# A change to a kernel

A Trainium2 kernel in raw Bass. Each change is traced through the code before it is run; then its result is given, and at the end why.

## The inputs

From the reference program:

~~~python
kernel_name = 'mk_conv_seq_d2_conv_nhwc128_r2_6e53fd'
~~~

The reference program's inputs, by name, type and shape:

~~~text
x: float32 [1, 256, 256, 64]
L0_conv_mask: float32 [1, 256, 256]
L0_conv_ln_w: float32 [64]
L0_conv_ln_b: float32 [64]
L0_conv_W_ap: float32 [64, 64]
L0_conv_b_ap: float32 [64]
L0_conv_W_ag: float32 [64, 64]
L0_conv_b_ag: float32 [64]
L0_conv_W_bp: float32 [64, 64]
L0_conv_b_bp: float32 [64]
L0_conv_W_bg: float32 [64, 64]
L0_conv_b_bg: float32 [64]
L0_conv_W_z: float32 [64, 64]
L0_conv_b_z: float32 [64]
L1_conv_ln1_w: float32 [64]
L1_conv_ln1_b: float32 [64]
L1_conv_left1: float32 [64, 64]
L1_conv_left2: float32 [64, 64]
L1_conv_right1: float32 [64, 64]
L1_conv_right2: float32 [64, 64]
L1_conv_ln2_w: float32 [64]
L1_conv_ln2_b: float32 [64]
L1_conv_out_w: float32 [64, 64]
L1_conv_gate: float32 [64, 64]
~~~

## The kernel

This version passes the check below. Parts that the changes do not touch are left out, as marked.

~~~python
from contextlib import ExitStack
import concourse.bass as bass
from concourse import mybir
F32 = mybir.dt.float32
BF16 = mybir.dt.bfloat16
ALU = mybir.AluOpType
ACT = mybir.ActivationFunctionType
P = 128
C = 64
N = 256
HALVES = N // P
EPS = 1e-5
ROOT_C = C ** 0.5
GUESS = float(0x5f375a86 - (1 << 30) - (1 << 22))
ROOT_FACTOR = 1.5 * ROOT_C
I32 = mybir.dt.int32
COLS = 8
STEPS = P // COLS
GRP = 16
GROUPS = P // GRP
CHUNKS = HALVES * GROUPS
CG = 8
GROUPS_C = C // CG
RING = 4
START = 4
def after(n):
    return START + 1 + n
QUADRANTS = [("z", 0, 0), ("z", 1, 0), ("z", 0, 1), ("z", 1, 1),
             ("x", 0, 0), ("x", 1, 0), ("x", 1, 1), ("x", 0, 1),
             ("p", 1, 1), ("p", 1, 0), ("p", 0, 0), ("p", 0, 1)]
X_BASE, P_BASE, LAST_BASE, M_END = 4 * STEPS, 8 * STEPS, 11 * STEPS, 12 * STEPS
def step(m):
    kind, rh, ch = QUADRANTS[m // STEPS]
    return kind, rh, ch, COLS * (m % STEPS)
def chunk_of(k):
    gens = [(0, "rhs", "col", 0), (0, "lhs", "row", 0), (0, "lhs", "row", 1), (0, "rhs", "col", 1)]
    if k < 4 * CHUNKS:
        layer, op, kind, half = gens[k // CHUNKS]
        i = k % CHUNKS
    elif k < 6 * CHUNKS:
        layer, op, kind, half = 1, ("lhs", "rhs")[k % 2], "row", 1
        i = (k - 4 * CHUNKS) // 2
    else:
        layer, op, kind, half = 1, ("rhs", "lhs")[k // CHUNKS - 6], "row", 0
        i = k % CHUNKS
    return layer, op, kind, half, i % GROUPS, i // GROUPS
DIRECT = CHUNKS
K_END = 8 * CHUNKS
LOAD_OF = {}
for _k in range(DIRECT, K_END):
    if _k < 4 * CHUNKS:
        LOAD_OF[_k] = _k
    elif _k < 6 * CHUNKS:
        LOAD_OF[_k] = 4 * CHUNKS + (_k - 4 * CHUNKS) // 2
    else:
        LOAD_OF[_k] = _k - CHUNKS
FIRST_OF = {}
LAST_OF = {_k: _k for _k in range(DIRECT)}
for _k in range(DIRECT, K_END):
    FIRST_OF.setdefault(LOAD_OF[_k], _k)
    LAST_OF[LOAD_OF[_k]] = _k
NEEDS = [2 * CHUNKS, 3 * CHUNKS, 4 * CHUNKS, 4 * CHUNKS, 6 * CHUNKS, 7 * CHUNKS, 8 * CHUNKS, 8 * CHUNKS]
RESTORED = {3: "lhs", 7: "rhs"}
UNITS = 2 * GROUPS_C
Z_LAGS = dict(load=-2, stats=0, centre=2, norm=2, high=2, low=3, turn_x=3, xt=4,
              col=4, store=5, project=4, gates=5, make=6)
X_LAGS = dict(turn=0, turn_out=0, mix=1, load=1, add=2, keep=3, stats=3, centre=5,
              norm=5, high=5, low=6, turn_x=7, xt=7, store=8, project=0, gates=0, make=1)
P_LAGS = dict(stats=-3, centre=-1, norm=0, turn=0, turn_out=1, mix=1, spread=-2,
              gate=0, gate_out=2, scale=2, load=2, residual=3, store=4, gate_load=-4, project=0, gates=1, make=1)
LATE_Z_LAGS = dict(Z_LAGS, turn_x=4, xt=5, col=5, store=6)
LAGS = {
    "z": Z_LAGS,
    "last z": LATE_Z_LAGS,
    "z in contraction": LATE_Z_LAGS,
    "second half": dict(LATE_Z_LAGS, project=0, gates=0, make=1, load=-4),
    "x with chunks": X_LAGS,
    "x alone": dict(X_LAGS, load=0, add=1, keep=2, stats=2, centre=4, norm=4, high=4,
# ... lines 79 to 85 left out
def schedule():
    ticks = []
    def tick(phase, m=None, halves=(), unit=None, spill=None):
        ticks.append((phase, m, tuple(halves), unit, spill))
    def contraction(q, steps={}, spills={}):
        for u in range(UNITS):
            tick("z in contraction", steps.get(u), unit=(q, u), spill=spills.get(u))
# ... lines 93 to 128 left out
Z_LATE = 56
OTHERS_AT = 7
TICKS = schedule()
T_END = len(TICKS)
def due_stages():
    steps, halves, of_half = {}, {}, {}
    for t, (phase, m, hs, _, _) in enumerate(TICKS):
        for stage, lag in LAGS.get(phase, {}).items():
            if stage in ("project", "gates", "make"):
                for h in hs:
                    halves.setdefault((stage, t + lag), []).append(h)
                    of_half[(stage, h)] = t + lag
            elif m is not None:
                steps.setdefault((stage, t + lag), []).append(m)
                of_half[(stage, "step", m)] = t + lag
    return steps, halves, of_half
DUE_STEPS, DUE_HALVES, TICK_OF = due_stages()
def due(stage, t, kinds="zxp"):
    return [m for m in DUE_STEPS.get((stage, t), []) if step(m)[0] in kinds]
def due_halves(stage, t):
    return DUE_HALVES.get((stage, t), [])
def unit_at(t):
    return TICKS[t][3] if 0 <= t < T_END else None
MASK_FIRST, FIRST_MASKS = 22, 3 * C // 4
def first_mask_at(t, on_pool):
    n = t - MASK_FIRST
    return n if 0 <= n < FIRST_MASKS and (n % 2 == 0) == on_pool else None
VECTOR_MASKS = {0: ("lhs", 1, 2), 1: ("lhs", 0, 2), 2: ("rhs", 0, 2)}
EARLY = range(DIRECT + GROUPS, DIRECT + GROUPS + 6)
def ring_before(n):
    return n - 8 if n in (DIRECT + 14, DIRECT + 15) else n - 2
def ring_uses(n):
    return (n - DIRECT) // 2 + 1 - (3 if n >= DIRECT + 14 else 0)
def load_tick(n):
    layer, _, kind, half, group, other = chunk_of(FIRST_OF[n])
    last = 2 * STEPS + STEPS - 1 if n in EARLY else 0
    if kind == "row":
        last = STEPS * (QUADRANTS.index(("z" if layer == 0 else "x", half, other)) + 1) - 1
    else:
        last = X_BASE - 1
    stored = TICK_OF[("store", "step", last)]
    if n in EARLY:
        return stored + (n - EARLY[0]) // 2
    free = TICK_OF[("project", 2 * LAST_OF[ring_before(n)] + 1)]
    return max(stored, free)
LOADS_AT = {}
for _n in sorted(FIRST_OF):
    LOADS_AT.setdefault(load_tick(_n), []).append(_n)
def count_groups():
    groups, before = 0, {}
    for _, _, halves, unit, _ in TICKS:
        for h in halves:
            before[h] = groups
        if unit and unit[1] % 2:
            groups += 1
    return before
GROUPS_BEFORE = count_groups()
def first_after_contraction(h):
    return GROUPS_BEFORE[h] != GROUPS_BEFORE.get(h - 2, 0)
def centre_on_pool(m):
    return m < P_BASE
def triangle_layers(nc, x, mask, ln_w, ln_b, W_ap, b_ap, W_ag, b_ag, W_bp, b_bp, W_bg, b_bg,
# ... lines 191 to 193 left out
    xt_dram = [nc.dram_tensor(f"xt{n}", [HALVES, P, GROUPS, N, GRP], BF16).ap() for n in range(2)]
    xcol_dram = nc.dram_tensor("xcol", [HALVES, P, P, P], BF16).ap()
    x1_dram = nc.dram_tensor("x1", [N, N, C], F32).ap()
    spill_dram = [nc.dram_tensor(f"spill{n}", [P, HALVES, C, P], F32).ap() for n in range(2)]
    with ExitStack() as ctx:
        def sb(name, shape, dt=F32):
            return ctx.enter_context(nc.sbuf_tensor(name, shape, dt))
        def sem(name):
            return ctx.enter_context(nc.semaphore(name))
        operand = {"lhs": sb("lhs", [P, HALVES, C, P]), "rhs": sb("rhs", [P, HALVES, C, P])}
# ... lines 204 to 209 left out
        mask_kj, mask_ki = masks[:, 0], masks[:, 1]
        xin = sb("xin", [P, RING, COLS, C])
        xc = sb("xc", [P, 2, COLS, C])
        split = sb("split", [P, 2, COLS, 2, C], BF16)
        gt = split[:, :, :, :, :].bitcast(F32).rearrange("p b t a c -> p b t (a c)")
        xt = sb("xt", [P, 2, GROUPS, GRP, GRP], BF16)
# ... lines 216 to 219 left out
        stats = sb("stats", [P, 4, COLS, 3])
        rstd = sb("rstd", [P, 2, 2, COLS])
        minus_var, guess, term = (sb(name, [P, 2, COLS]) for name in ("minus_var", "guess", "term"))
# ... lines 223 to 231 left out
        banks = [ctx.enter_context(nc.psum_tensor(f"bank{n}", [P, 2, 512], F32)) for n in range(2)]
        ps_t = ctx.enter_context(nc.psum_tensor("ps_t", [P, COLS // 2, P], F32))
        ps_w = ctx.enter_context(nc.psum_tensor("ps_w", [P, COLS, C], F32))
        ps_x = ctx.enter_context(nc.psum_tensor("ps_x", [P, 2, COLS, P], BF16))
        ps_g = [ps_x[:, n].bitcast(F32).rearrange("p t c -> p (t c)").rearrange(
            "p (t c) -> p t c", c=C) for n in range(2)]
        first_loaded, loaded = sem("first_loaded"), sem("loaded")
# ... lines 239 to 242 left out
        x_landed = [sem(f"x_landed{n}") for n in range(RING)]
        x_stored = [sem(f"x_stored{n}") for n in range(RING)]
        chunk_landed = [sem(f"chunk_landed{n}") for n in range(2)]
        early_landed = [sem(f"early_landed{n}") for n in range(len(EARLY))]
        gchunk_landed = [sem(f"gchunk_landed{n}") for n in range(2)]
        gate_spread = sem("gate_spread")
        xt_stored = [sem(f"xt_stored{n}") for n in range(2)]
        col_done = sem("col_done")
        col_stored = [sem(f"col_stored{n}") for n in range(4)]
        spilled = [[sem(f"spilled{n}{kh}") for kh in range(HALVES)] for n in range(2)]
        restored = [sem(f"restored{n}") for n in range(2)]
        stats_done, newton, rooted = sem("stats_done"), sem("newton"), sem("rooted")
        centred_v, centred_p = sem("centred_v"), sem("centred_p")
        normed, high_done, low_done = sem("normed"), sem("high_done"), sem("low_done")
        x_turned, xt_done = sem("x_turned"), sem("xt_done")
        projected, gated, made = sem("projected"), sem("gated"), sem("made")
        masked_p, masked_d, masked_v = sem("masked_p"), sem("masked_d"), sem("masked_v")
        contracted, quad_done = sem("contracted"), sem("quad_done")
        turned, turned_out = sem("turned"), sem("turned_out")
        mixed, added = sem("mixed"), sem("added")
        gate_mm, gate_sig, scaled, summed = (sem("gate_mm"), sem("gate_sig"), sem("scaled"),
                                             sem("summed"))
        def centred_by(m):
            return (centred_p, after(m)) if m < P_BASE else (centred_v, after(m - P_BASE))
        scratch = quad[:, :, :].rearrange("p j c -> p (j c)")
        at = [0]
        def temp(rows, width):
            at[0] += width
            assert at[0] <= 6144
            return scratch[0:rows, at[0] - width:at[0]]
        staged = [scratch[:, 6144 + 512 * n:6144 + 512 * (n + 1)].bitcast(BF16) for n in range(4)]
        sig_staged = [sig[:, n].rearrange("p c t -> p (c t)").bitcast(BF16) for n in range(2)]
        SIG_STAGED = Z_LATE
        def col_buffer(m):
            if m < 2 * STEPS:
                return chunk[:, (m // 2) % 2, P * COLS * (m % 2):P * COLS * (m % 2 + 1)]
            if m < SIG_STAGED:
                return staged[m % 4]
            return sig_staged[m % 2]
# ... lines 282 to 299 left out
        PAIRED = X_BASE + 2 * STEPS + 1
        opair_2 = masks[:, 0].rearrange("p h n -> p (h n)").rearrange("p (n k) -> p n k", k=P)
        def opair_of(m):
            return opair_2 if PAIRED <= m < P_BASE and m % 2 else opair[:, :, :]
        def pairs_of_buffers(m):
            return 2 if PAIRED <= m < P_BASE else 1
        def gchunk_of(w):
            return gchunk if w < CHUNKS else chunk[:, w % 2]
        def column(v):
            return v.rearrange("(c a) -> c a", a=1)
        def row(v):
            return v.rearrange("(a c) -> a c", a=1)
        def set_loads(n):
            dst, wg, wv, bg, bv, layer = sets[n]
            todo = [(raw[n][:, 0:C], wg)]
            if wv is not None:
                todo.append((raw[n][:, C:2 * C], wv))
            if bg is not None:
                todo += [(bias_row[n][:, 0:C], row(bg)), (bias_row[n][:, C:2 * C], row(bv))]
            return todo
        def norm_loads(n):
            w, b = ((ln_w, ln_b), (ln1_w, ln1_b))[n]
            return [(norm_w[n], column(w)), (norm_b[n], column(b))]
        FIRST_SET, OTHER_SETS = 1, (0, 2, 3, 4)
# ... lines 324 to 332 left out
        FIRST_LOADED = 16 * len(first_loads)
        LOADED = 16 * (len(loads) + len(act_loads) + len(loads_diag))
        def by_group(columns):
            return columns.rearrange("p (g j r) -> p j g r", g=GROUPS, r=GRP)
        def by_vector(columns):
            return columns.rearrange("p (j g r) -> p j g r", g=GROUPS, r=GRP)
        block = ctx.enter_context(nc.Block())
        @block.sync
        def _(sp):
            for s in x_stored:
                sp.sem_inc(s, 16)
            def load_x(m):
                kind, rh, ch, c0 = step(m)
                sp.wait_ge(*centred_by(m - RING))
                if m - RING >= X_BASE:
                    sp.wait_ge(x_stored[m % RING], 16 * ((m - RING - X_BASE) // RING + 2))
                if m == P_BASE:
                    for n in range(RING):
                        sp.wait_ge(x_stored[n], 16 * (4 * STEPS // RING + 1))
                src = x1_dram if kind == "p" else x3
                sp.dma_start(xin[:, m % RING], src[rh * P:(rh + 1) * P, ch * P + c0:ch * P + c0 + COLS, :]
                             ).then_inc(x_landed[m % RING], 16)
# ... lines 355 to 375 left out
            def load_gate(m):
                _, rh, ch, c0 = step(m)
                w = (m - P_BASE) // 2
                if w == 0:
                    for b in range(2):
                        sp.wait_ge(xt_stored[b], 16 * 32)
                if w == CHUNKS:
                    sp.wait_ge(projected, after(2 * K_END - 1))
                sp.wait_ge(gate_spread, after(w - 1 if w < CHUNKS else w - 2))
                sp.dma_start(gchunk_of(w).rearrange("p (g j r) -> p g j r", g=GROUPS, r=GRP),
                             xt_dram[1][rh, :, :, ch * P + c0:ch * P + c0 + GRP, :]
                             ).then_inc(gchunk_landed[w % 2], 16)
            def store_x(m):
                _, rh, ch, c0 = step(m)
                sp.wait_ge(added, after(m - X_BASE))
                sp.dma_start(x1_dram[rh * P:(rh + 1) * P, ch * P + c0:ch * P + c0 + COLS, :],
                             xin[:, m % RING]).then_inc(x_stored[m % RING], 16)
            def store_xt(m):
                kind, rh, ch, c0 = step(m)
                pair = m // 2
                sp.wait_ge(xt_done, after(m))
                sp.dma_start(xt_dram[kind == "x"][rh, :, :, ch * P + c0 - COLS:ch * P + c0 + COLS, :],
                             xt[:, pair % 2]).then_inc(xt_stored[pair % 2], 16)
            def store_cols(m):
                _, rh, _, c0 = step(m)
                sp.wait_ge(col_done, after(m))
                sp.dma_start(xcol_dram[rh, :, c0:c0 + COLS, :],
                             col_buffer(m).rearrange("p (j r) -> p j r", r=P)
                             ).then_inc(col_stored[m % 4], 16)
            def store_out(m):
                _, rh, ch, c0 = step(m)
                sp.wait_ge(summed, after(m - P_BASE))
                sp.dma_start(out3[rh * P:(rh + 1) * P, ch * P + c0:ch * P + c0 + COLS, :],
                             xin[:, m % RING]).then_inc(x_stored[m % RING], 16)
            def spill(layer, kh, part):
                if layer == 0:
                    if kh == 0:
                        sp.wait_ge(masked_p, C // 4 + C // 32 * (part + 1))
                        sp.wait_ge(masked_d, C // 4 + C // 32 * (part + 1))
                    else:
                        sp.wait_ge(masked_v, UNITS // 4 * (part + 1))
                else:
                    sp.wait_ge(made, after(2 * (NEEDS[4] - (0 if kh else CHUNKS)) - 1))
                cs = slice(C // 4 * part, C // 4 * (part + 1))
                sp.dma_start(spill_dram[layer][:, kh, cs, :],
                             operand["lhs" if layer == 0 else "rhs"][:, kh, cs, :]
                             ).then_inc(spilled[layer][kh], 16)
            def restore(layer, group):
                q = 2 if layer == 0 else 6
                if group == 0:
                    for kh in range(HALVES):
                        sp.wait_ge(spilled[layer][kh], 16 * 4)
                sp.wait_ge(contracted, after(GROUPS_C * q + group))
                cs = slice(CG * group, CG * (group + 1))
                sp.dma_start(operand["lhs" if layer == 0 else "rhs"][:, :, cs, :],
                             spill_dram[layer][:, :, cs, :]).then_inc(restored[layer], 16)
# ... lines 432 to 440 left out
            for t in range(T_END):
# ... lines 442 to 459 left out
                    spill(*TICKS[t][4])
                unit = unit_at(t)
                if unit and unit[0] in (2, 6) and unit[1] % 2:
                    restore(0 if unit[0] == 2 else 1, unit[1] // 2)
            for n in range(RING):
                sp.wait_ge(x_stored[n], 16 * (1 + 8 * STEPS // RING))
        @block.gpsimd
        def _(pool):
            g = nc.gpsimd
            for s in (centred_p, summed, normed):
                pool.sem_inc(s, START)
            g.memset(ident[:, :], 0.0).then_inc(idents, 1)
            for n in range(2):
                last = g.memset(w_out[n][:, :], 0.0)
            last.then_inc(zeroed, 1)
            g.memset(ones_b[:, :], 1.0).then_inc(idents, 1)
            pool.wait_ge(idents, 2)
            g.affine_select(out=ident[:, :], in_=ident[:, :], compare_op=ALU.not_equal, fill=1.0,
                            base=0, pattern=[[-1, P]], channel_multiplier=1).then_inc(idents, 1)
            def mask_operand(n):
                kh, c = n // (C // 4) % 2, 4 * (n % (C // 4))
                op, table = ("rhs", mask_kj) if n < 2 * C // 4 else ("lhs", mask_ki)
                if n == 0:
                    pool.wait_ge(ready, 2)
                if c == 0:
                    pool.wait_ge(made, after(CHUNKS * (n // (C // 4) + 1) - 1))
                part = operand[op][:, kh, c:c + 4, :]
                g.tensor_tensor(part, part, table[:, kh, 0:P].unsqueeze(1).broadcast_to([P, 4, P]),
                                ALU.mult).then_inc(masked_p, 1)
            def centre(m):
                h = m % 2
                pool.wait_ge(stats_done, after(m))
                pool.wait_ge(low_done, after(m - 2))
                g.tensor_tensor(xc[:, h, :, 1:], xin[:, m % RING, :, 1:],
                                stats[:, m % 4, :, 1:2].broadcast_to([P, COLS, C - 1]),
                                ALU.subtract).then_inc(centred_p, 1)
            def normalise(m):
                h, lo = m % 2, 0 if m >= P_BASE else 1
                pool.wait_ge(*centred_by(m))
                pool.wait_ge(rooted, after(m // 2))
                g.tensor_tensor(xc[:, h, :, lo:], xc[:, h, :, lo:],
                                rstd[:, m // 2 % 2, h].unsqueeze(2).broadcast_to([P, COLS, C - lo]),
                                ALU.mult).then_inc(normed, 1)
            def add_residual(m):
                pool.wait_ge(scaled, after(m - P_BASE))
                pool.wait_ge(x_landed[m % RING], 16 * (m // RING + 1))
                g.tensor_tensor(xin[:, m % RING], xin[:, m % RING], gt[:, m % 2], ALU.add
                                ).then_inc(summed, 1)
            for t in range(T_END):
                for m in due("centre", t, "zx"):
                    centre(m)
                for m in due("norm", t):
                    normalise(m)
                for m in due("residual", t):
                    add_residual(m)
                if first_mask_at(t, True) is not None:
                    mask_operand(first_mask_at(t, True))
        @block.scalar
        def _(act):
            a = nc.scalar
            for s in (high_done, xt_done, col_done, gated, quad_done, turned_out, gate_sig,
                      gate_spread):
                act.sem_inc(s, START)
            for dst, src in act_loads:
                act.dma_start(dst, src).then_inc(loaded, 16)
            act.wait_ge(idents, 3)
            def gates(h):
                s = h % 2
                act.wait_ge(projected, after(h))
                act.wait_ge(made, after(h - 2))
                if h in (64, 65):
                    act.wait_ge(col_stored[s], 16 * STEPS // 2)
                    act.wait_ge(col_stored[s + 2], 16 * STEPS // 2)
                v = banks[s][:, :, :].rearrange("p b (t c) -> p c (b t)", c=2 * C)
                a.activation(sig[:, s], v[:, 0:C, :], ACT.Sigmoid).then_inc(gated, 1)
            def high(m):
                h = m % 2
                act.wait_ge(normed, after(m))
                act.wait_ge(x_turned, after(m - 2))
                a.activation(split[:, h, :, 0, 1:], xc[:, h, :, 1:], ACT.Copy
                             ).then_inc(high_done, 1)
            def turn_out(m):
                o = m - X_BASE
                act.wait_ge(turned, after(o))
                act.wait_ge(mixed, after(o - pairs_of_buffers(m)))
                if m == PAIRED:
                    act.wait_ge(masked_v, 3 * UNITS)
                if m < P_BASE:
                    a.activation(opair_of(m), ps_t[:, :, :], ACT.Copy).then_inc(turned_out, 1)
                else:
                    a.activation(opair_of(m), ps_t[:, :, :], ACT.Identity, scale=ln2[:, 0:1],
                                 bias=ln2[:, 1:2]).then_inc(turned_out, 1)
            def xt_out(m):
                h, pair = m % 2, m // 2
                act.wait_ge(x_turned, after(m))
                if pair >= 2:
                    act.wait_ge(xt_stored[pair % 2], 16 * (pair // 2))
                a.activation(xt[:, pair % 2, :, COLS * h:COLS * (h + 1), :].rearrange("p g j r -> p j g r"),
                             ps_x[:, h].rearrange("p j (g r) -> p j g r", r=GRP), ACT.Copy
                             ).then_inc(xt_done, 1)
            def col_out(m):
                act.wait_ge(x_turned, after(m))
                if m < 2 * STEPS:
                    act.wait_ge(projected, after(m - 4))
                elif m < SIG_STAGED:
                    if m == 2 * STEPS:
                        act.wait_ge(ready, 2)
                    if m - 4 >= 2 * STEPS:
                        act.wait_ge(col_stored[m % 4], 16 * ((m - 4 - 2 * STEPS) // 4 + 1))
                else:
                    act.wait_ge(made, after(2 * NEEDS[0] - 1))
                    if m - 2 >= SIG_STAGED:
                        act.wait_ge(col_stored[(m - 2) % 4], 16 * ((m - 2 - 2 * STEPS) // 4 + 1))
                a.activation(col_buffer(m).rearrange("p (j r) -> p j r", r=P), ps_x[:, m % 2], ACT.Copy
                             ).then_inc(col_done, 1)
            def gate_out(m):
                n, h = m - P_BASE, m % 2
                act.wait_ge(gate_mm, after(n))
                act.wait_ge(summed, after(n - 2))
                if n < 2:
                    act.wait_ge(x_turned, after(P_BASE - 1))
                a.activation(gt[:, h], ps_g[h], ACT.Sigmoid).then_inc(gate_sig, 1)
            def spread_gate(m):
                w = (m - P_BASE) // 2
                act.wait_ge(gchunk_landed[w % 2], 16 * (w // 2 + 1))
                act.wait_ge(gate_mm, after(2 * w - 3))
                if w == 1:
                    act.wait_ge(mixed, after(4 * STEPS - 1))
                a.activation(by_vector(gspread[w % 2]), by_group(gchunk_of(w)), ACT.Copy).then_inc(gate_spread, 1)
            def fill_quadrant(e):
                q, n = e // GROUPS_C, e % GROUPS_C
                if e == 0:
                    for b in range(4):
                        act.wait_ge(col_stored[b], 16 * (SIG_STAGED - 2 * STEPS) // 4)
                if q in (5, 6) and n == 0:
                    act.wait_ge(*centred_by(P_BASE + (q - 4) * STEPS - 1))
                act.wait_ge(contracted, after(e))
                dst = last_quad[:, :, n] if q == 7 else quad[:, :, n * CG:(n + 1) * CG]
                a.activation(dst, banks[n % 2][:, :, :].rearrange("p b (c j) -> p j (b c)", j=P),
                             ACT.Copy).then_inc(quad_done, 1)
            for t in range(T_END):
# ... lines 601 to 609 left out
                for h in due_halves("gates", t):
                    gates(h)
                for m in due("high", t):
                    high(m)
                for m in due("turn_out", t):
                    turn_out(m)
                for m in due("spread", t):
                    if m % 2 == 0:
                        spread_gate(m)
        @block.vector
        def _(dve):
            v = nc.vector
            for s in (stats_done, rooted, centred_v, low_done, made, added, scaled):
                dve.sem_inc(s, START)
            chain = [0]
            def link(ins):
                chain[0] += 1
                ins.then_inc(prep_v, 1)
                dve.wait_ge(prep_v, chain[0])
            for h in range(2):
                v.memset(split[:, h, :, 0, 0:1], 1.0)
                v.memset(split[:, h, :, 1, 0:1], 0.0)
            dve.wait_ge(idents, 3)
            v.tensor_copy(ident_b[:, :], ident[:, :]).then_inc(basics, 1)
            def prepare_first():
                v.memset(fold, 0.0)
                link(v.memset(put_bias[0], 0.0))
                for h in range(2):
                    last = v.tensor_scalar(fold[:, h * C + 1:(h + 1) * C], ident[0:C, 1:C], ROOT_FACTOR, None,
                                           ALU.mult)
                link(last)
                for h in range(2):
                    v.memset(fold[0:1, h * C + 1:(h + 1) * C], -ROOT_FACTOR)
                dve.wait_ge(first_loaded, FIRST_LOADED)
                v.tensor_copy(put_bias[0][:, 0:1], norm_b[0])
                link(v.tensor_scalar(scaled_w[FIRST_SET], raw[FIRST_SET], norm_w[0], None, ALU.mult))
            def keep_first():
                w = sets[FIRST_SET][0]
                dve.wait_ge(prep_pe, 1)
                link(v.tensor_copy(w[:, 0, :], prep_ps[FIRST_SET]))
                v.tensor_tensor(w[:, 1, :], prep_ps[FIRST_SET], w[:, 0, :], ALU.subtract).then_inc(ready, 1)
            def prepare_others():
                v.memset(put_bias[1], 0.0)
                link(v.memset(bz_rows[:, :], 0.0))
                dve.wait_ge(loaded, LOADED)
                v.tensor_copy(put_bias[1][:, 0:1], norm_b[1])
                for n in OTHER_SETS:
                    last = v.tensor_scalar(scaled_w[n], raw[n], norm_w[sets[n][5]], None, ALU.mult)
                link(last)
            def prepare_bias():
                link(v.tensor_copy(bz_part[0], bz))
                link(v.tensor_tensor(bz_rest[0], bz, bz_part[0], ALU.subtract))
                link(v.tensor_copy(bz_part[1], bz_rest[0]))
                link(v.tensor_tensor(bz_rest[1], bz_rest[0], bz_part[1], ALU.subtract))
                link(v.tensor_copy(bz_part[2], bz_rest[1]))
                for n in range(3):
                    v.tensor_copy(bz_rows[32 * n:32 * n + 1, :], bz_part[n][32 * n:32 * n + 1, :])
# ... lines 667 to 679 left out
            def make(h):
                layer, op, kind, half, group, other = chunk_of(h // 2)
                s = h % 2
                if first_after_contraction(h):
                    dve.wait_ge(contracted, after(GROUPS_BEFORE[h] - 1))
                if h // 2 == 2 * CHUNKS:
                    dve.wait_ge(spilled[0][0], 16 * 4)
                if h // 2 == 2 * CHUNKS + GROUPS:
                    dve.wait_ge(spilled[0][1], 16 * 4)
                if h // 2 == 6 * CHUNKS:
                    dve.wait_ge(spilled[1][0], 16 * 4)
                if h // 2 == 6 * CHUNKS + GROUPS:
                    dve.wait_ge(spilled[1][1], 16 * 4)
                dve.wait_ge(gated, after(h))
                dst = operand[op][:, other, :, GRP * group + COLS * s:GRP * group + COLS * (s + 1)]
                ps = banks[s][:, :, :].rearrange("p b (t c) -> p c (b t)", c=2 * C)
                v.tensor_tensor(dst, ps[:, C:2 * C, :], sig[:, s], ALU.mult).then_inc(made, 1)
            def mask_operand(n):
                kh, c = n // (C // 4) % 2, 4 * (n % (C // 4))
                op, table = ("rhs", mask_kj) if n < 2 * C // 4 else ("lhs", mask_ki)
                if c == 4:
                    dve.wait_ge(made, after(CHUNKS * (n // (C // 4) + 1) - 1))
                part = operand[op][:, kh, c:c + 4, :]
                v.tensor_tensor(part, part, table[:, kh, 0:P].unsqueeze(1).broadcast_to([P, 4, P]),
                                ALU.mult).then_inc(masked_d, 1)
            def mask_unit(q, u):
                op, low_kh, high_kh = VECTOR_MASKS[q]
                table, half = (mask_ki, P * (q == 1)) if op == "lhs" else (mask_kj, P)
                dve.wait_ge(made, after(2 * NEEDS[q] - 1))
                part = operand[op][:, low_kh:high_kh, CG // 2 * u:CG // 2 * (u + 1), :]
                v.tensor_tensor(part, part, table[:, low_kh:high_kh, half:half + P].unsqueeze(2).broadcast_to(
                    [P, high_kh - low_kh, CG // 2, P]), ALU.mult).then_inc(masked_v, 1)
            def statistics(m):
                kind, _, _, c0 = step(m)
                dve.wait_ge(*centred_by(m - 4))
                dve.wait_ge(rooted, after(m // 2 - 2))
                if kind == "z":
                    dve.wait_ge(x_landed[m % RING], 16 * (m // RING + 1))
                if kind == "x":
                    dve.wait_ge(added, after(m - X_BASE))
                if kind == "p":
                    dve.wait_ge(quad_done, after(GROUPS_C * (5 + (m - P_BASE) // STEPS) - 1))
                for c in range(0, COLS, 2):
# ... lines 723 to 729 left out
                    if c == COLS - 2:
                        last.then_inc(stats_done, 1)
                    root_in_gap()
            unfinished = []
            def root(pair, n):
                before = 8 * pair
                if n == 0:
                    dve.wait_ge(rooted, after(pair - 1))
                    dve.wait_ge(stats_done, after(2 * pair + 1))
                    v.tensor_scalar(minus_var[:, :, :], stats[:, 2 * (pair % 2):2 * (pair % 2) + 2, :, 2],
                                    C * EPS, -0.5, ALU.add, ALU.mult).then_inc(newton, 1)
                if n == 1:
                    dve.wait_ge(newton, before + 1)
                    v.tensor_scalar(guess[:, :, :].bitcast(I32), minus_var[:, :, :].bitcast(I32),
                                    -0.5, GUESS, ALU.mult, ALU.add).then_inc(newton, 1)
                if n in (2, 6):
                    dve.wait_ge(newton, before + n)
                    v.tensor_tensor(term[:, :, :], guess[:, :, :], guess[:, :, :], ALU.mult).then_inc(newton, 1)
                if n == 3:
                    dve.wait_ge(newton, before + 3)
                    v.tensor_tensor(term[:, :, :], term[:, :, :], minus_var[:, :, :], ALU.mult).then_inc(newton, 1)
                if n == 4:
                    dve.wait_ge(newton, before + 4)
                    v.scalar_tensor_tensor(term[:, :, :], term[:, :, :], 5 / 3, term[:, :, :], ALU.add, ALU.mult
                                           ).then_inc(newton, 1)
                if n == 5:
                    dve.wait_ge(newton, before + 5)
                    v.scalar_tensor_tensor(guess[:, :, :], term[:, :, :], 1.25, guess[:, :, :], ALU.add, ALU.mult
                                           ).then_inc(newton, 1)
                if n == 7:
                    dve.wait_ge(newton, before + 7)
                    v.scalar_tensor_tensor(term[:, :, :], term[:, :, :], 2.25, minus_var[:, :, :], ALU.mult, ALU.mult
                                           ).then_inc(newton, 1)
                if n == 8:
                    dve.wait_ge(newton, before + 8)
                    dve.wait_ge(normed, after(2 * pair - 3))
                    v.scalar_tensor_tensor(rstd[:, pair % 2], term[:, :, :], 1.5, guess[:, :, :], ALU.add, ALU.mult
                                           ).then_inc(rooted, 1)
            def root_in_gap():
                if unfinished:
                    pair, n = unfinished.pop()
                    root(pair, n)
                    if n < 8:
                        unfinished.append((pair, n + 1))
            def add(m):
                dve.wait_ge(mixed, after(m - X_BASE))
                dve.wait_ge(x_landed[m % RING], 16 * (m // RING + 1))
                v.tensor_tensor(xin[:, m % RING], xin[:, m % RING], ps_w[:, :, :], ALU.add
                                ).then_inc(added, 1)
            def centre(m):
                h, c0 = m % 2, step(m)[3]
                if m - 2 >= P_BASE:
                    dve.wait_ge(turned, after(m - X_BASE - 2))
                else:
                    dve.wait_ge(low_done, after(m - 2))
                dve.wait_ge(stats_done, after(m))
                mean = stats[:, m % 4, :, 1:2]
                if m >= LAST_BASE:
                    v.tensor_tensor(xc[:, h].rearrange("p t (g c) -> p t g c", c=CG), last_quad[:, c0:c0 + COLS],
                                    mean.unsqueeze(3).broadcast_to([P, COLS, GROUPS_C, CG]),
                                    ALU.subtract).then_inc(centred_v, 1)
                else:
                    v.tensor_tensor(xc[:, h], quad[:, c0:c0 + COLS, :], mean.broadcast_to([P, COLS, C]),
                                    ALU.subtract).then_inc(centred_v, 1)
            def low(m):
                h = m % 2
                dve.wait_ge(high_done, after(m))
                v.tensor_tensor(split[:, h, :, 1, 1:], xc[:, h, :, 1:], split[:, h, :, 0, 1:],
                                ALU.subtract).then_inc(low_done, 1)
            def scale(m):
                n, h = m - P_BASE, m % 2
                dve.wait_ge(gate_sig, after(n))
                dve.wait_ge(mixed, after(m - X_BASE))
                v.tensor_tensor(gt[:, h], ps_w[:, :, :], gt[:, h], ALU.mult).then_inc(scaled, 1)
            for t in range(T_END):
                halves = due_halves("make", t)
                begun_earlier = list(unfinished)
                root_in_gap()
                for m in due("stats", t):
                    statistics(m)
                for m in due("stats", t):
                    while unfinished:
                        root_in_gap()
                    if m % 2:
                        unfinished.append((m // 2, 0))
                        root_in_gap()
                for m in due("low", t):
                    low(m)
                    root_in_gap()
                for h in halves:
                    make(h)
                    root_in_gap()
                unit = unit_at(t)
                if unit and unit[0] in VECTOR_MASKS:
                    mask_unit(*unit)
                    root_in_gap()
                if first_mask_at(t, False) is not None:
                    mask_operand(first_mask_at(t, False))
                    root_in_gap()
                for m in due("scale", t):
                    scale(m)
                    root_in_gap()
                for m in due("centre", t, "p"):
                    centre(m)
                    root_in_gap()
                for m in due("add", t):
                    add(m)
                    root_in_gap()
                while begun_earlier and unfinished and unfinished[0][0] == begun_earlier[0][0]:
                    root_in_gap()
                if t == 1:
# ... lines 841 to 850 left out
        def _(pe):
# ... lines 852 to 855 left out
            def prepare(n):
                w = C if sets[n][2] is None else 2 * C
                dst = prep_ps[n][:, 0:w]
                mm(dst, fold, scaled_w[n], start=True, stop=False)
                last = mm(dst, put_bias[sets[n][5]], raw[n], start=False, stop=sets[n][3] is None)
                if sets[n][3] is not None:
                    last = mm(dst, ident[0:1, :], bias_row[n], start=False, stop=True)
                return last
            def prepare_first():
                pe.wait_ge(prep_v, 3)
                pe.wait_ge(first_loaded, FIRST_LOADED)
                prepare(FIRST_SET).then_inc(prep_pe, 1)
            def prepare_others():
                pe.wait_ge(prep_v, 6)
                pe.wait_ge(loaded, LOADED)
                for n in OTHER_SETS:
                    prepare(n)
                for kh in range(HALVES):
                    for ih in range(HALVES):
                        last = nc.tensor.transpose(ps_t[:, 2 * kh + ih, :],
                                                   mask_kj[:, ih, kh * P:(kh + 1) * P], ident[:, :])
                last.then_inc(prep_pe, 1)
            def project(h):
# ... lines 879 to 887 left out
                else:
# ... lines 889 to 892 left out
                    else:
                        pe.wait_ge(chunk_landed[n % 2], 16 * ring_uses(n))
                        buf = chunk[:, n % 2]
                pe.wait_ge(made, after(h - 2))
                if first_after_contraction(h):
                    pe.wait_ge(quad_done, after(GROUPS_BEFORE[h] - 2 + s))
                w = (w_lhs if op == "lhs" else w_rhs)[layer]
                ps = banks[s][:, :, :].rearrange("p b (t c) -> p (b t) c", c=2 * C)
                for n in range(COLS):
# ... lines 902 to 904 left out
                    else:
                        x_vec = buf.rearrange("p (j r) -> p j r", r=P)[:, vec, :]
                    mm(ps[:, n, :], x_vec, w[:, 0, :], start=True, stop=False)
                    last = mm(ps[:, n, :], x_vec, w[:, 1, :], start=False, stop=True)
                last.then_inc(projected, 1)
            def contract(q, u):
                e, part = GROUPS_C * q + u // 2, u % 2
                if u == 0:
                    pe.wait_ge(made, after(2 * NEEDS[q] - 1))
                if q == 0:
                    pe.wait_ge(masked_p, (FIRST_MASKS - UNITS + u) // 2 + 1)
                    pe.wait_ge(masked_d, (FIRST_MASKS - UNITS + u + 1) // 2)
                if q in VECTOR_MASKS:
                    pe.wait_ge(masked_v, UNITS * q + u + 1)
                if part == 0:
                    if q in RESTORED:
                        pe.wait_ge(restored[0 if q < 4 else 1], 16 * (u // 2 + 1))
                    pe.wait_ge(quad_done, after(e - 2))
                bank = banks[(u // 2) % 2][:, :, :].rearrange("p b (c j) -> p (b c) j", j=P)
                for n in range(CG // 2 * part, CG // 2 * (part + 1)):
                    c = u // 2 * CG + n
                    for kh in range(HALVES):
                        last = mm(bank[:, n], operand["lhs"][:, kh, c, :], operand["rhs"][:, kh, c, :],
                                  start=kh == 0, stop=kh == HALVES - 1)
                if part == 1:
                    last.then_inc(contracted, 1)
            def turn(m):
                o, c0 = m - X_BASE, step(m)[3]
                pe.wait_ge(turned_out, after(o - 1))
                if m < P_BASE:
                    pe.wait_ge(quad_done, after(GROUPS_C * (o // STEPS + 1) - 1))
                    src = quad[:, c0:c0 + COLS, :].rearrange("p (a b) c -> p a (b c)", b=2)
                else:
                    pe.wait_ge(normed, after(m))
                    src = xc[:, m % 2].rearrange("p (a b) c -> p a (b c)", b=2)
                for n in range(COLS // 2):
                    last = nc.tensor.transpose(ps_t[:, n, :], src[:, n, :], ident[:, :])
                last.then_inc(turned, 1)
            def mix(m):
                o = m - X_BASE
                pe.wait_ge(turned_out, after(o))
                pe.wait_ge(added, after(min(o - 1, 4 * STEPS - 1)))
                if m < P_BASE:
                    layer = 0
                    mm(ps_w[:, :, :], ones_b[:, :],
                       bz_rows[:, :].unsqueeze(1).broadcast_to([P, COLS, C]), start=True, stop=True)
                else:
                    layer = 1
                    pe.wait_ge(scaled, after(m - P_BASE - 1))
                for n in range(COLS // 2):
                    last = mm(ps_w[:, 2 * n:2 * n + 2, :], opair_of(m)[:, n, :], w_out[layer][:, :],
                              start=layer == 1, stop=True,
                              skip_group_check=layer == 0)
                last.then_inc(mixed, 1)
            def turn_x(m):
                h = m % 2
                pe.wait_ge(low_done, after(m))
                pe.wait_ge(xt_done, after(m - 2))
                pe.wait_ge(col_done, after(min(m - 2, X_BASE - 1)))
                for n in range(COLS):
                    last = nc.tensor.transpose(ps_x[:, h, n, :],
                                               split[:, h, n].rearrange("p a c -> p (a c)"),
                                               ident_b[:, :])
                last.then_inc(x_turned, 1)
            def gate_product(m):
                n, h = m - P_BASE, m % 2
                if n < 2:
                    pe.wait_ge(xt_done, after(P_BASE - 1))
                pe.wait_ge(gate_spread, after(n // 2))
                pe.wait_ge(gate_sig, after(n - 2))
                for c in range(COLS):
                    x_vec = gspread[(n // 2) % 2].rearrange("p (j r) -> p j r", r=P)[:, COLS * h + c, :]
                    mm(ps_g[h][:, c, :], x_vec, w_gate[:, 0, :], start=True, stop=False)
                    last = mm(ps_g[h][:, c, :], x_vec, w_gate[:, 1, :], start=False, stop=True)
                last.then_inc(gate_mm, 1)
# ... lines 980 to 998 left out
_INS = ['x', 'L0_conv_mask', 'L0_conv_ln_w', 'L0_conv_ln_b', 'L0_conv_W_ap', 'L0_conv_b_ap',
# ... lines 1000 to 1003 left out
_OUTS = [((1, 256, 256, 64), 'float32')]
def kernel(**inputs):
# ... lines 1006 to 1011 left out
    for name in _INS:
        a = _np.ascontiguousarray(inputs[name])
        arrays[f"in_{name}_dram"] = a
        args.append(nc.dram_tensor(f"in_{name}_dram", a.shape, _mybir.dt.from_np(a.dtype), kind="ExternalInput").ap())
    for i, (shape, dtype) in enumerate(_OUTS):
        dt = _mybir.dt.from_np(_np.dtype(dtype))
        args.append(nc.dram_tensor(f"out_{i}_dram", shape, dt, kind="ExternalOutput").ap())
# ... lines 1019 to 1023 left out
~~~

## The check

Each version is built for the chip and then run in the instruction-level simulator with its race detector on. The run must end, and the outputs must be finite and agree with the reference within bounds. A version can fail by a data race, a semaphore race, a deadlock, NaN or inf, wrong values, a read of memory that it has not written, or a refusal by the build. The simulator fills memory that was never written with NaN and refuses most reads of bytes that still belong to an earlier tile.

## Change 1, to the kernel above

~~~diff
--- before.py
+++ after.py
@@ -62,7 +62,7 @@
 NEEDS = [2 * CHUNKS, 3 * CHUNKS, 4 * CHUNKS, 4 * CHUNKS, 6 * CHUNKS, 7 * CHUNKS, 8 * CHUNKS, 8 * CHUNKS]
 RESTORED = {3: "lhs", 7: "rhs"}
 UNITS = 2 * GROUPS_C
-Z_LAGS = dict(load=-2, stats=0, centre=2, norm=2, high=2, low=3, turn_x=3, xt=4,
+Z_LAGS = dict(load=-2, stats=0, centre=1, norm=2, high=2, low=3, turn_x=3, xt=4,
               col=4, store=5, project=4, gates=5, make=6)
 X_LAGS = dict(turn=0, turn_out=0, mix=1, load=1, add=2, keep=3, stats=3, centre=5,
               norm=5, high=5, low=6, turn_x=7, xt=7, store=8, project=0, gates=0, make=1)
@@ -150,9 +150,8 @@
 def unit_at(t):
     return TICKS[t][3] if 0 <= t < T_END else None
 MASK_FIRST, FIRST_MASKS = 22, 3 * C // 4
-def first_mask_at(t, on_pool):
-    n = t - MASK_FIRST
-    return n if 0 <= n < FIRST_MASKS and (n % 2 == 0) == on_pool else None
+def first_masks_at(t):
+    return range(max(0, t - MASK_FIRST), min(FIRST_MASKS, t - MASK_FIRST + 1))
 VECTOR_MASKS = {0: ("lhs", 1, 2), 1: ("lhs", 0, 2), 2: ("rhs", 0, 2)}
 EARLY = range(DIRECT + GROUPS, DIRECT + GROUPS + 6)
 def ring_before(n):
@@ -253,10 +252,10 @@
         restored = [sem(f"restored{n}") for n in range(2)]
         stats_done, newton, rooted = sem("stats_done"), sem("newton"), sem("rooted")
         centred_v, centred_p = sem("centred_v"), sem("centred_p")
-        normed, high_done, low_done = sem("normed"), sem("high_done"), sem("low_done")
+        normed_v, normed_p, high_done, low_done = sem("normed_v"), sem("normed_p"), sem("high_done"), sem("low_done")
         x_turned, xt_done = sem("x_turned"), sem("xt_done")
         projected, gated, made = sem("projected"), sem("gated"), sem("made")
-        masked_p, masked_d, masked_v = sem("masked_p"), sem("masked_d"), sem("masked_v")
+        masked_p, masked_v = sem("masked_p"), sem("masked_v")
         contracted, quad_done = sem("contracted"), sem("quad_done")
         turned, turned_out = sem("turned"), sem("turned_out")
         mixed, added = sem("mixed"), sem("added")
@@ -264,6 +263,14 @@
                                              sem("summed"))
         def centred_by(m):
             return (centred_p, after(m)) if m < P_BASE else (centred_v, after(m - P_BASE))
+        def normed_by(m):
+            return (normed_v, after(m)) if m < X_BASE else (normed_p, after(m - X_BASE))
+        def roots_of(pair):
+            if 2 * pair < X_BASE:
+                return ps_w[:, pair % 2, 0:2 * COLS].rearrange("p (s t) -> p s t", s=2)
+            return rstd[:, pair % 2]
+        def root_of(m):
+            return roots_of(m // 2)[:, m % 2]
         scratch = quad[:, :, :].rearrange("p j c -> p (j c)")
         at = [0]
         def temp(rows, width):
@@ -410,8 +417,7 @@
             def spill(layer, kh, part):
                 if layer == 0:
                     if kh == 0:
-                        sp.wait_ge(masked_p, C // 4 + C // 32 * (part + 1))
-                        sp.wait_ge(masked_d, C // 4 + C // 32 * (part + 1))
+                        sp.wait_ge(masked_p, 2 * C // 4 + C // 16 * (part + 1))
                     else:
                         sp.wait_ge(masked_v, UNITS // 4 * (part + 1))
                 else:
@@ -466,7 +472,7 @@
         @block.gpsimd
         def _(pool):
             g = nc.gpsimd
-            for s in (centred_p, summed, normed):
+            for s in (centred_p, summed, normed_p):
                 pool.sem_inc(s, START)
             g.memset(ident[:, :], 0.0).then_inc(idents, 1)
             for n in range(2):
@@ -498,22 +504,22 @@
                 pool.wait_ge(*centred_by(m))
                 pool.wait_ge(rooted, after(m // 2))
                 g.tensor_tensor(xc[:, h, :, lo:], xc[:, h, :, lo:],
-                                rstd[:, m // 2 % 2, h].unsqueeze(2).broadcast_to([P, COLS, C - lo]),
-                                ALU.mult).then_inc(normed, 1)
+                                root_of(m).unsqueeze(2).broadcast_to([P, COLS, C - lo]),
+                                ALU.mult).then_inc(normed_p, 1)
             def add_residual(m):
                 pool.wait_ge(scaled, after(m - P_BASE))
                 pool.wait_ge(x_landed[m % RING], 16 * (m // RING + 1))
                 g.tensor_tensor(xin[:, m % RING], xin[:, m % RING], gt[:, m % 2], ALU.add
                                 ).then_inc(summed, 1)
             for t in range(T_END):
+                for n in first_masks_at(t):
+                    mask_operand(n)
                 for m in due("centre", t, "zx"):
                     centre(m)
-                for m in due("norm", t):
+                for m in due("norm", t, "xp"):
                     normalise(m)
                 for m in due("residual", t):
                     add_residual(m)
-                if first_mask_at(t, True) is not None:
-                    mask_operand(first_mask_at(t, True))
         @block.scalar
         def _(act):
             a = nc.scalar
@@ -534,7 +540,7 @@
                 a.activation(sig[:, s], v[:, 0:C, :], ACT.Sigmoid).then_inc(gated, 1)
             def high(m):
                 h = m % 2
-                act.wait_ge(normed, after(m))
+                act.wait_ge(*normed_by(m))
                 act.wait_ge(x_turned, after(m - 2))
                 a.activation(split[:, h, :, 0, 1:], xc[:, h, :, 1:], ACT.Copy
                              ).then_inc(high_done, 1)
@@ -619,7 +625,7 @@
         @block.vector
         def _(dve):
             v = nc.vector
-            for s in (stats_done, rooted, centred_v, low_done, made, added, scaled):
+            for s in (stats_done, rooted, centred_v, normed_v, low_done, made, added, scaled):
                 dve.sem_inc(s, START)
             chain = [0]
             def link(ins):
@@ -694,14 +700,6 @@
                 dst = operand[op][:, other, :, GRP * group + COLS * s:GRP * group + COLS * (s + 1)]
                 ps = banks[s][:, :, :].rearrange("p b (t c) -> p c (b t)", c=2 * C)
                 v.tensor_tensor(dst, ps[:, C:2 * C, :], sig[:, s], ALU.mult).then_inc(made, 1)
-            def mask_operand(n):
-                kh, c = n // (C // 4) % 2, 4 * (n % (C // 4))
-                op, table = ("rhs", mask_kj) if n < 2 * C // 4 else ("lhs", mask_ki)
-                if c == 4:
-                    dve.wait_ge(made, after(CHUNKS * (n // (C // 4) + 1) - 1))
-                part = operand[op][:, kh, c:c + 4, :]
-                v.tensor_tensor(part, part, table[:, kh, 0:P].unsqueeze(1).broadcast_to([P, 4, P]),
-                                ALU.mult).then_inc(masked_d, 1)
             def mask_unit(q, u):
                 op, low_kh, high_kh = VECTOR_MASKS[q]
                 table, half = (mask_ki, P * (q == 1)) if op == "lhs" else (mask_kj, P)
@@ -762,8 +760,8 @@
                                            ).then_inc(newton, 1)
                 if n == 8:
                     dve.wait_ge(newton, before + 8)
-                    dve.wait_ge(normed, after(2 * pair - 3))
-                    v.scalar_tensor_tensor(rstd[:, pair % 2], term[:, :, :], 1.5, guess[:, :, :], ALU.add, ALU.mult
+                    dve.wait_ge(*normed_by(2 * pair - 3))
+                    v.scalar_tensor_tensor(roots_of(pair), term[:, :, :], 1.5, guess[:, :, :], ALU.add, ALU.mult
                                            ).then_inc(rooted, 1)
             def root_in_gap():
                 if unfinished:
@@ -776,6 +774,13 @@
                 dve.wait_ge(x_landed[m % RING], 16 * (m // RING + 1))
                 v.tensor_tensor(xin[:, m % RING], xin[:, m % RING], ps_w[:, :, :], ALU.add
                                 ).then_inc(added, 1)
+            def normalise(m):
+                h = m % 2
+                dve.wait_ge(*centred_by(m))
+                dve.wait_ge(rooted, after(m // 2))
+                v.tensor_tensor(xc[:, h, :, 1:], xc[:, h, :, 1:],
+                                root_of(m).unsqueeze(2).broadcast_to([P, COLS, C - 1]),
+                                ALU.mult).then_inc(normed_v, 1)
             def centre(m):
                 h, c0 = m % 2, step(m)[3]
                 if m - 2 >= P_BASE:
@@ -813,6 +818,9 @@
                     if m % 2:
                         unfinished.append((m // 2, 0))
                         root_in_gap()
+                for m in due("norm", t, "z"):
+                    normalise(m)
+                    root_in_gap()
                 for m in due("low", t):
                     low(m)
                     root_in_gap()
@@ -822,9 +830,6 @@
                 unit = unit_at(t)
                 if unit and unit[0] in VECTOR_MASKS:
                     mask_unit(*unit)
-                    root_in_gap()
-                if first_mask_at(t, False) is not None:
-                    mask_operand(first_mask_at(t, False))
                     root_in_gap()
                 for m in due("scale", t):
                     scale(m)
@@ -912,8 +917,7 @@
                 if u == 0:
                     pe.wait_ge(made, after(2 * NEEDS[q] - 1))
                 if q == 0:
-                    pe.wait_ge(masked_p, (FIRST_MASKS - UNITS + u) // 2 + 1)
-                    pe.wait_ge(masked_d, (FIRST_MASKS - UNITS + u + 1) // 2)
+                    pe.wait_ge(masked_p, FIRST_MASKS - UNITS + u + 1)
                 if q in VECTOR_MASKS:
                     pe.wait_ge(masked_v, UNITS * q + u + 1)
                 if part == 0:
@@ -935,7 +939,7 @@
                     pe.wait_ge(quad_done, after(GROUPS_C * (o // STEPS + 1) - 1))
                     src = quad[:, c0:c0 + COLS, :].rearrange("p (a b) c -> p a (b c)", b=2)
                 else:
-                    pe.wait_ge(normed, after(m))
+                    pe.wait_ge(*normed_by(m))
                     src = xc[:, m % 2].rearrange("p (a b) c -> p a (b c)", b=2)
                 for n in range(COLS // 2):
                     last = nc.tensor.transpose(ps_t[:, n, :], src[:, n, :], ident[:, :])
@@ -946,6 +950,8 @@
                 pe.wait_ge(added, after(min(o - 1, 4 * STEPS - 1)))
                 if m < P_BASE:
                     layer = 0
+                    if o == 0:
+                        pe.wait_ge(*normed_by(X_BASE - 1))
                     mm(ps_w[:, :, :], ones_b[:, :],
                        bz_rows[:, :].unsqueeze(1).broadcast_to([P, COLS, C]), start=True, stop=True)
                 else:
~~~

### Trace

1. The hunks in diff order.
- `Z_LAGS` moves `centre` from 2 to 1. `LATE_Z_LAGS` and "second half" inherit this.
- `first_masks_at(t)` replaces `first_mask_at`, so all 48 first masks go to Pool.
- `normed` splits into `normed_v` and `normed_p`. `masked_d` goes.
- `normed_by`, `roots_of` and `root_of` are new. For z, the roots move from `rstd` (SBUF) to `ps_w` (PSUM).
- `spill` and `contract` get new `masked_p` counts.
- Pool: masks run first in a tick, and `normalise` covers only x and p.
- Scalar: `high` waits on `normed_by`.
- Vector: `normed_v` is seeded, the mask block is removed, `root` n=8 uses the new names, and a z `normalise` is placed between the roots and `low`.
- PE: `turn` waits on `normed_by`, and `mix` at o=0 waits for `normed_by(X_BASE - 1)`.

2. Centre at lag 1. Pool waits `stats_done, after(m)` and `low_done, after(m - 2)`. The previous readers of `xc[:, m % 2]` are `high(m-2)` and `low(m-2)`. `low` itself waits for `high_done`, so both are covered. With steps on consecutive ticks, `low(m-2)` falls at tick T(m)+1, the same tick as the centre but on another engine, and it does not depend on `centre(m)`. This closes.

3. First masks. At t=21 the range is `range(0, 0)`; at t=22 it is `range(0, 1)`; at t=54, n=32; at t=69, n=47; at t=70, `range(48, 48)` is empty. That is one mask per tick. `contract(0, u)` waits 48-16+u+1 = 33+u, so mask 32+u is done, and that mask covers channels 4u to 4u+3, exactly the unit's half group. The spill of part 0 waits 32+4 = 36, which covers channels 0 to 15. Part 3 waits 48. The counts close. Whether `made` for n=0, 16 and 32 arrives before Pool blocks depends on `schedule`, which is partly left out.

4. Names and seeds. `normed_v` and `normed_p` both start at 4. `normed_by(63)` is `normed_v >= 68`, and 64 increments on 4 reach it. `normed_by(64)` is `normed_p >= 5`. Pair 0 waits `normed_by(-3)`, value 2, already met. Pair 33 waits `normed_by(63)`, and pair 34 waits `normed_by(65)`, value 6. No remaining printed line names `normed` or `masked_d`.

5. Operand legality. `roots_of` is [P, 2, 8] fp32 in one row of `ps_w`, which is one 2 KiB bank. The Trainium skill's PSUM page allows 4-byte VectorE writes there and at most one PSUM tensor input. The new `normalise` reads `xc` from SBUF and the roots from PSUM, which is one PSUM input. GpSimd gets `rstd` for x and p only, so it never touches PSUM.

6. Who else uses `ps_w`? `mix` is PE's first printed use, and at o=0 it now waits for the last z normalise. `prep_ps` is a PSUM view whose definition is left out. Banks, `ps_t`, `ps_x` and `ps_w` fill all eight banks, and `prepare_others` fills `ps_t` with mask transposes, so `ps_w` is a candidate home. If `prep_ps` lies there, PE writes and Vector root accesses would be unordered. No printed line settles it, so it stays only a possible fault.

7. Does z `normalise` on Vector always come after its own root in Vector's program order? It waits `rooted, after(m // 2)`, and only `root(pair, 8)` on that same engine increments `rooted`. A wait ahead of that instruction can never be met. Root steps n=0..8 are issued by `root_in_gap`, one per call, nine in all.

8. A middle trip, with m=20 at tick T. Tick T+1 runs stats(21), appends pair 10 and issues n=0. At T+2, stats(22) is due, so `while unfinished: root_in_gap()` drains pair 10 before `normalise(20)`. This trip closes. The drain exists only inside `for m in due("stats", t)`, so the question becomes a pair with no stats due on the following tick.

9. The last pair is 31, with m=62 and 63. After m=63 the next stats is for x, with lag 3 from an x tick that comes after the z ticks. So no stats is due at T63+1, and the drain does not run there. Take T63 = T62+1. `normalise(62)` is due at T62+2 = T63+1, and gaps must be counted up to it.
- T63: pair 31 is appended after stats(63), so the gaps inside stats(63) precede it. The append issues n=0, at most one gap follows each of the z `normalise` and the `low` due in that tick, and at most one follows `mask_unit`.
- The end-of-tick loop tests `begun_earlier`, captured before the append, so it does not drain pair 31 at T63.
- T63+1: the opening `root_in_gap()` gives one more.

Without makes this is at most five of nine.

10. Can makes at T63 supply four more? `col_out(56)` waits `made, after(2 * NEEDS[0] - 1)`, that is halves 0 to 63, since Z_LATE is 56. It is due at T56+5, and `high(60)` at T60+2 is later on Scalar. `low(60)`, on Vector by T63, waits for that `high`, and stands before the makes in its tick. So makes 0 to 63 must precede it for the passing code to end. Halves 64 and 65 cannot come early either: `gates` waits there for `col_stored[s]` and `col_stored[s + 2]` at 16*8 each, which includes steps 62 and 63, and those are turned and stored after T63. So T63 has no makes.

11. Other spacing. If T63 = T62+2, `normalise(62)` is due in the very tick that appends pair 31, after only n=0. If T63 is later still, stats(63) itself is behind the wait. No spacing rescues it.

12. Why did the old placement work? `normalise(62)` sat on Pool and could wait. The first dependent Vector instruction was `low(62)` at T62+3. At T63+1 the closing `while begun_earlier and unfinished ...` finished pair 31 before it. The new call sits at T63+1 ahead of that closing loop, so Vector stands at the latest at `dve.wait_ge(rooted, after(31))`, value 36, with the count there at 35 and its own remaining root steps behind it.

13. Consequences. Scalar stops at the `high` of that step, and PE and the other queues follow. Nothing else increments `rooted`.

14. Weighing. Counts, seeds, operand rules and the `ps_w` reuse at `mix` hold. A conflict with `prep_ps` is possible but rests on unseen lines. The self-wait of Vector at `normalise(62)` follows from printed lines on every schedule that the passing kernel allows. The forecast is a hang near the end of the z steps.

Verdict before the run: it deadlocks (chance of passing: 9 in 100).

### Result

The version failed with a data race.

~~~text
PsumBankConflict: PSUM bank conflict (core 0): DVE READ(ps_w) and the earlier PE WRITE(ps_w) both use PSUM bank 5, partitions 0-31, and nothing orders them: the earlier instruction is PE instruction #132 and engine DVE is only synchronized with PE instructions through #83.
Prior Instruction I-10331 :  PE Matmult wait:S[loaded]>=336 out=[dt.float32@ps_w_set:[[512, 128], [1, 128]]] in=[dt.float32@quad_set+576:[[8192, 64], [1, 128]], dt.float32@quad_set+1412:[[8192, 64], [1, 128]]] start_tensor_calc=True stop_tensor_calc=False tile_size=(64, 128) tile_position=(0, 0) 
Current Instruction I-5425 : DVE TensorTensor wait:S[rooted]>=8 out=[dt.float32@xc_set+513:[[1024, 128], [64, 8], [1, 63]]] in=[dt.float32@xc_set+513:[[1024, 128], [64, 8], [1, 63]], dt.float32@ps_w_set+72:[[512, 128], [1, 8], [0, 63]]] op=AluOpType.mult  update:S[normed_v]++1
~~~

## Trying a fix

Step 6 named this: `prepare(0)`, PE #132 after `loaded>=336`, fills `ps_w` columns 0-127. Vector's read at element 72 is `root_of(7)`; PE is known only through #83. Early roots need other storage; `rstd` is free. Steps 8 to 12 add a hidden self-wait, mended too.

~~~diff
--- before.py
+++ after.py
@@ -267,5 +267,5 @@
             return (normed_v, after(m)) if m < X_BASE else (normed_p, after(m - X_BASE))
         def roots_of(pair):
-            if 2 * pair < X_BASE:
+            if 2 * STEPS <= 2 * pair < X_BASE:
                 return ps_w[:, pair % 2, 0:2 * COLS].rearrange("p (s t) -> p s t", s=2)
             return rstd[:, pair % 2]
@@ -820,4 +820,6 @@
                         root_in_gap()
                 for m in due("norm", t, "z"):
+                    while unfinished and unfinished[0][0] <= m // 2:
+                        root_in_gap()
                     normalise(m)
                     root_in_gap()
~~~

Pairs 0 to 15 stay in `rstd`. Pair 16 needs `statistics(33)`, hence `centre(29)`, which Pool issues after `mask_operand(0)` has waited for `ready` at 2; likely that follows the last preparation read of `ps_w`. The drain issues all nine root steps before the dependent `normalise`, and its `normed_by(2 * pair - 3)` is already issued. Remaining risk: Pool's first masks now precede `centre` and may wait for a make of a later tick. Chance of passing: 77 in 100.

The patched version passed the check.

The passing run bears out the bank fault; the patched version was not run on a chip. It cures that fault. Half of the move to PSUM is given up: pairs 0 to 15 stay in `rstd`, and only pairs 16 to 31 use `ps_w`. That `ready` at 2 follows the last preparation read is a guess at left-out lines. The drain was not tested alone, so the hang stays unproven by runs.

## Why change 1 failed

The rule is the one for PSUM banks on the Trainium skill's PSUM page: accesses of two engines to one bank and quadrant have to be kept apart, whichever columns they use.

Before the change the z roots lived in `rstd`, an SBUF tensor that no printed matmul touches.

A chip could be harmed: where the two accesses meet in time, the page gives a `PSUM_COLLISION`. The columns that `prepare` writes also contain both root slots, so PE could overwrite the roots.

The trace in hindsight. Step 6 reached the place and let it go: "No printed line settles it, so it stays only a possible fault." Elimination would have gone further. `banks` (4), `ps_t`, `ps_w` (1 each) and `ps_x` (2) fill eight banks, so `prep_ps` must alias one. `prepare_others` fills all 512 columns of `ps_t` right after preparing, `turn_x` and `project` claim the others early, and `ps_w` alone seemed idle until `mix`. `OTHERS_AT = 7`, whose use is left out, by its name puts that work among the first z ticks, where the first roots are used.

Step 14 then ranked a hang at m=62 above a conflict that comes at m=7. The run stopped first, so the hang of steps 7 to 13 was never reached. Its count stands, and it was likely a real, later fault. In the patched version `while unfinished and unfinished[0][0] <= m // 2:` issues the pair's remaining root steps before `normalise`, so Vector no longer waits for its own later instruction.

To carry over. When a change moves data into a PSUM tensor that seemed idle, count the eight banks, locate every other access to its bank, those through aliases included, and find what orders each access by another engine against the new ones. Rank the faults by when they are met.
